# A change to a kernel

A Trainium2 kernel in raw Bass. Each change is traced through the code before it is run; then its result is given, and at the end why.

## The inputs

From the reference program:

~~~python
kernel_name = 'mk_adaln_d1_jaxref_r4_1d2b17'
_drawn_inputs = setup_inputs
def setup_inputs(seed: int=0):
    np.random.seed(seed)
    _w = jnp.asarray
    def _L0_attn_setup():
        import jax, jax.numpy as jnp
        import numpy as np
        HIDDEN = 1024
        HEAD_DIM = 128
        N_Q_HEADS = 32
        N_KV_HEADS = 8
        SLIDING_WINDOW = 256
        ROPE_THETA = 10000.0
        BATCH, SEQ = (1, 512)
        def _rope(t, pos):
            d = t.shape[-1]
            half = d // 2
            inv_freq = ROPE_THETA ** (-jnp.arange(half, dtype=jnp.float32) / half)
            ang = pos[:, None].astype(jnp.float32) * inv_freq[None, :]
            cos = jnp.cos(ang)[None, :, None, :]
            sin = jnp.sin(ang)[None, :, None, :]
            t1, t2 = (t[..., :half], t[..., half:])
            return jnp.concatenate([t1 * cos - t2 * sin, t1 * sin + t2 * cos], axis=-1)
        key = jax.random.key(seed)
        ks = jax.random.split(key, 5)
        w_scale = HIDDEN ** (-0.5)
        return {'x': jax.random.normal(ks[0], (BATCH, SEQ, HIDDEN), jnp.float32), 'wq': jax.random.normal(ks[1], (HIDDEN, N_Q_HEADS * HEAD_DIM), jnp.float32) * w_scale, 'wk': jax.random.normal(ks[2], (HIDDEN, N_KV_HEADS * HEAD_DIM), jnp.float32) * w_scale, 'wv': jax.random.normal(ks[3], (HIDDEN, N_KV_HEADS * HEAD_DIM), jnp.float32) * w_scale, 'wo': jax.random.normal(ks[4], (N_Q_HEADS * HEAD_DIM, HIDDEN), jnp.float32) * w_scale}
    _L0_attn_in = _L0_attn_setup()
    def _L0_ffn_setup():
        import jax, jax.numpy as jnp
        import numpy as np
        N_EXPERTS = 8
        TOP_K = 2
        D_MODEL = 1024
        RANK = 64
        key = jax.random.key(seed)
        k0, k1, k2, k3 = jax.random.split(key, 4)
        inputs = jax.random.normal(k0, (4, 512, D_MODEL), dtype=jnp.float32)
        gate_w = jax.random.normal(k1, (N_EXPERTS, D_MODEL), dtype=jnp.float32) * 0.02
        lora_A = jax.random.normal(k2, (N_EXPERTS, RANK, D_MODEL), dtype=jnp.float32) * 0.02
        lora_B = jax.random.normal(k3, (N_EXPERTS, D_MODEL, RANK), dtype=jnp.float32) * 0.02
        return {'inputs': inputs, 'gate_w': gate_w, 'lora_A': lora_A, 'lora_B': lora_B}
    _L0_ffn_in = _L0_ffn_setup()
    _L0_c = _w((lambda *s: np.random.randn(*s).astype(np.float32) * 0.05)(4, 1024))
    _L0_wmod = _w((lambda *s: np.random.randn(*s).astype(np.float32) * 0.05)(1024, 6 * 1024) * 1024 ** (-0.5))
    _d = {'L0_attn_x': _L0_attn_in['x'], 'L0_attn_wq': _L0_attn_in['wq'], 'L0_attn_wk': _L0_attn_in['wk'], 'L0_attn_wv': _L0_attn_in['wv'], 'L0_attn_wo': _L0_attn_in['wo'], 'L0_ffn_gate_w': _L0_ffn_in['gate_w'], 'L0_ffn_lora_A': _L0_ffn_in['lora_A'], 'L0_ffn_lora_B': _L0_ffn_in['lora_B'], 'L0_c': _L0_c, 'L0_wmod': _L0_wmod}
    _x0 = _d['L0_attn_x']
    _d['L0_attn_x'] = jax.random.normal(jax.random.fold_in(jax.random.key(seed), 1), (4, 512, 1024), dtype=_x0.dtype)
    del _x0
    return _d
def setup_inputs(seed=0):
    import zlib
    import numpy as np
    out = dict(_drawn_inputs(seed))
    spreads = {}
    factors = {'L0_ffn_gate_w': 3.524, 'L0_ffn_lora_A': 3.049, 'L0_ffn_lora_B': 3.055}
    for name, (base, spread) in spreads.items():
        noise = np.random.default_rng([zlib.crc32(name.encode()), seed]).standard_normal(out[name].shape)
        drawn = base * np.exp(spread * noise) if base else spread * noise
        out[name] = jnp.asarray(drawn.astype(out[name].dtype))
    for name, factor in factors.items():
        out[name] = (out[name] * factor).astype(out[name].dtype)
    return out
~~~

## The kernel

This version passes the check below. Parts that the changes do not touch are left out, as marked.

~~~python
from contextlib import ExitStack
import numpy as np
import concourse.bass as bass
from concourse import mybir
F32 = mybir.dt.float32
F32R = mybir.dt.float32r
U32 = mybir.dt.uint32
ALU = mybir.AluOpType
ACT = mybir.ActivationFunctionType
P = 128
BATCH, SEQ, D = 4, 512, 1024
HEADS, KV = 32, 8
GQ = HEADS // KV
HD = 128
WINDOW = 256
KT = D // P
QT = SEQ // P
UNITS = QT * GQ
SCALE = HD ** -0.5
EPS = 1e-5
E, R = 8, 64
ET = E * R // P
TILES = BATCH * QT
FAR = 3.0e38
NEG = -3.0e38
GROUPS = BATCH * KV
NC = 10
FAST_N = 256
LA = 3
LAG = 3
V_TURN = LA + 2
def key_tiles(i):
    return list(range(max(0, i - WINDOW // P), i + 1))
def constants():
# ... lines 35 to 42 left out
    return {
# ... lines 44 to 47 left out
        "iota": np.tile(np.arange(E, dtype=np.float32), (P, 1)),
    }
def adaln_block(nc, x, wq, wk, wv, wo, gate_w, lora_a, lora_b, c, wmod, cos, sin, mask, ident, iota, out):
    x_rows = x.rearrange("b s d -> (b s) d")
    out_rows = out.rearrange("b s d -> (b s) d")
    mod_d = nc.dram_tensor("mod_scratch", (6 * BATCH, D), F32, kind="Internal").ap()
    x1_d = nc.dram_tensor("x1_scratch", (BATCH * SEQ, D), F32, kind="Internal").ap()
    with ExitStack() as top:
        def sb(stack, name, shape, dt=F32):
            return stack.enter_context(nc.sbuf_tensor(name, shape, dt))
        def sem(name):
            return top.enter_context(nc.semaphore(name))
        bank = [top.enter_context(nc.psum_tensor(f"bank{i}", [P, 512], F32)) for i in range(8)]
        ident_t = sb(top, "ident_t", [P, P])
        modT = [sb(top, f"modT{l}", [P, BATCH, 2, KT]) for l in range(2)]
        modcur = sb(top, "modcur", [P, 1, 2, KT])
        barrier = sem("barrier")
        def plain(ins):
            return ins.wait_op(barrier, 5, "sem-ge")
        def phase_end(eng, k):
            eng.drain().then_inc(barrier, 1)
            eng.wait_ge(barrier, 5 * (k + 1))
        p0 = ExitStack()
        wm = [sb(p0, f"wm{i}", [P, KT, 512]) for i in range(2)]
        c_rows = sb(p0, "c_rows", [BATCH, D])
        c_sig = sb(p0, "c_sig", [BATCH, D])
        cT = sb(p0, "cT", [P, KT, BATCH])
        mrow = [sb(p0, f"mrow{i}", [BATCH, 512]) for i in range(2)]
        mabs = sb(p0, "mabs", [BATCH, 512])
        msgn = sb(p0, "msgn", [BATCH, 512])
        p0.close()
        NM = 6 * D // 512
        s_wm = [sem(f"s_wm{i}") for i in range(2)]
        s_c0 = sem("s_c0"); s_id = sem("s_id")
        s_sig = sem("s_sig"); s_v0 = sem("s_v0"); s_ct = sem("s_ct"); s_ctc = sem("s_ctc")
        s_mm0 = sem("s_mm0"); s_mr = sem("s_mr"); s_mt = sem("s_mt"); s_mc = sem("s_mc"); s_md = [sem("s_md0"), sem("s_md1")]
        def is_gate(j):
            return (j // 2) % 3 == 2
        def p0_sp(eng):
            eng.dma_start(ident_t[:], ident).then_inc(s_id, 16)
            eng.dma_start(c_rows[:], c).then_inc(s_c0, 16)
            for j in range(NM):
                if j >= 2:
                    eng.wait_ge(s_mm0, j - 1)
                eng.dma_start(wm[j % 2][:], wmod[:, j * 512:(j + 1) * 512].rearrange("(k p) n -> p k n", p=P)).then_inc(s_wm[j % 2], 16)
        def p0_act(eng):
            eng.wait_ge(s_c0, 16)
            eng.activation(c_sig[:], c_rows[:], ACT.Exp, scale=-1.0).then_inc(s_sig, 1)
            gates = 0
            for j in range(NM):
                eng.wait_ge(s_mm0, j + 1)
                if not is_gate(j):
                    if j >= 2 and not is_gate(j - 2):
                        eng.wait_ge(s_mt, sum(not is_gate(q) for q in range(j - 1)))
                    if j >= 2 and is_gate(j - 2):
                        eng.wait_ge(s_md[j % 2], 16 * sum(is_gate(q) for q in range(j % 2, j - 1, 2)))
                    eng.activation(mrow[j % 2][:], bank[j % 2][0:BATCH, :], ACT.Copy).then_inc(s_mr, 1)
                else:
                    eng.wait_ge(s_v0, v0_done[j])
                    q = j // 2 * BATCH
                    eng.dma_start(mod_d[q:q + BATCH, (j % 2) * 512:(j % 2 + 1) * 512], mrow[j % 2][:]).then_inc(s_md[j % 2], 16)
            for i in range(2):
                eng.wait_ge(s_md[i], 16 * sum(is_gate(q) for q in range(i, NM, 2)))
        v0_done, at = {}, 3
        for j in range(NM):
            at += 6 if is_gate(j) else 1
            v0_done[j] = at
        def p0_dve(eng):
            eng.wait_ge(s_sig, 1)
            eng.tensor_scalar(c_sig[:], c_sig[:], 1.0, None, ALU.add).then_inc(s_v0, 1)
            eng.wait_ge(s_v0, 1)
            eng.reciprocal(c_sig[:], c_sig[:]).then_inc(s_v0, 1)
            eng.wait_ge(s_v0, 2)
            eng.tensor_tensor(c_rows[:], c_rows[:], c_sig[:], ALU.mult).then_inc(s_v0, 1)
            eng.wait_ge(s_ct, 1)
            eng.tensor_copy(cT[:], bank[2][:, 0:KT * BATCH].rearrange("p (k b) -> p k b", b=BATCH)).then_inc(s_ctc, 1)
            turned = 0
            for j in range(NM):
                part, half = divmod(j, 2)
                if is_gate(j):
                    eng.wait_ge(s_mm0, j + 1)
                    if j >= 2 and not is_gate(j - 2):
                        eng.wait_ge(s_mt, turned)
                    v = v0_done[j] - 6
                    acc = bank[j % 2][0:BATCH, :]
                    steps = [
                        lambda: eng.tensor_scalar(mabs[:], acc, -1.0, None, ALU.mult),
                        lambda: eng.tensor_tensor(mabs[:], mabs[:], acc, ALU.max),
                        lambda: eng.tensor_scalar(mabs[:], mabs[:], 0.25, None, ALU.max),
                        lambda: eng.tensor_scalar(msgn[:], acc, 0.0, 2.0, ALU.is_ge, ALU.mult),
                        lambda: eng.tensor_scalar(msgn[:], msgn[:], -1.0, None, ALU.add),
                        lambda: eng.tensor_tensor(mrow[j % 2][:], msgn[:], mabs[:], ALU.mult),
                    ]
                    for n, step in enumerate(steps):
                        eng.wait_ge(s_v0, v + n)
                        step().then_inc(s_v0, 1)
                else:
                    turned += 1
                    eng.wait_ge(s_mt, turned)
                    src = bank[2 + turned % 2][:, 0:4 * BATCH].rearrange("p (k b) -> p b k", b=BATCH)
                    dst = modT[part // 3][:, :, part % 3, half * 4:half * 4 + 4]
                    eng.tensor_scalar(dst, src, float(part % 3), None, ALU.add).then_inc(s_v0, 1)
            eng.wait_ge(s_v0, v0_done[NM - 1])
        def p0_pe(eng):
            eng.wait_ge(s_id, 16)
            eng.wait_ge(s_v0, 3)
            for k in range(KT):
                m = eng.transpose(bank[2][:, k * BATCH:(k + 1) * BATCH], c_rows[:, k * P:(k + 1) * P], ident_t[0:BATCH, 0:BATCH])
            m.then_inc(s_ct, 1)
            eng.wait_ge(s_ctc, 1)
            turned = 0
            def turn(j):
                nonlocal turned
                if is_gate(j):
                    return
                turned += 1
                eng.wait_ge(s_mr, turned)
                if turned >= 3:
                    prev = [q for q in range(NM) if not is_gate(q)][turned - 3]
                    eng.wait_ge(s_v0, v0_done[prev])
                for k in range(4):
                    m = eng.transpose(bank[2 + turned % 2][:, k * BATCH:(k + 1) * BATCH], mrow[j % 2][:, k * P:(k + 1) * P],
                                      ident_t[0:BATCH, 0:BATCH])
                m.then_inc(s_mt, 1)
            for j in range(NM):
                eng.wait_ge(s_wm[j % 2], 16 * (j // 2 + 1))
                if j >= 2:
                    if is_gate(j - 2):
                        eng.wait_ge(s_v0, v0_done[j - 2])
                    else:
                        eng.wait_ge(s_mr, sum(not is_gate(q) for q in range(j - 1)))
                for k in range(KT):
                    m = eng.matmul(bank[j % 2][0:BATCH, :], cT[:, k, :], wm[j % 2][:, k, :], start=k == 0, stop=k == KT - 1)
                m.then_inc(s_mm0, 1)
                if j:
                    turn(j - 1)
            turn(NM - 1)
        p1 = ExitStack()
        def sl(pair, f):
            return tuple(f(t) for t in pair)
        def split_pair(stack, name, shape):
            return sb(stack, name + "_hi", shape, F32R), sb(stack, name + "_lo", shape, F32R)
        w_o = split_pair(p1, "w_o", [P, GQ, D])
        qo = split_pair(p1, "qo", [P, GQ, SEQ])
# ... lines 192 to 196 left out
        hT = split_pair(p1, "hT", [P, KT, SEQ])
# ... lines 198 to 200 left out
        rotated = [sb(p1, f"rotated{i}", [P, SEQ]) for i in range(2)]
# ... lines 202 to 214 left out
            xb = sb(a, "xb", [P, QT, D])
# ... lines 216 to 219 left out
        s_split = sem("s_split")
        s_proj = sem("s_proj")
        s_wo = sem("s_wo")
# ... lines 223 to 225 left out
        s_qk = sem("s_qk")
# ... lines 227 to 233 left out
        LN_STEPS = 3 * QT + 8
        s_wor = sem("s_wor")
# ... lines 236 to 247 left out
        def load_chunk(eng, slot, j, g):
            src, pat, kw = chunk_source(j, g)
            dst = stage[slot][:]
            if pat:
                dst = dst.rearrange(pat, **kw)
            eng.dma_start(dst, src).then_inc(s_stage[slot], 16)
        def p1_sp(eng):
            for t, src in ((cos_t, cos), (sin_t, sin), (mask_t, mask)):
                eng.dma_start(t[:], src).then_inc(s_cst, 16)
            load_chunk(eng, 0, 5, 0)
            with eng.Fori(0, GROUPS) as n:
                for j in range(NC):
                    eng.wait_ge(s_split, 10 * n + j + 1)
                    load_chunk(eng, (1 + j) % 2, j, (n + 1) % KV if j == 5 else n % KV)
        s_hi = sem("s_hi")
        def chunk(j):
            slot = (1 + j) % 2
# ... lines 265 to 276 left out
        def act_chunk(eng, n, j):
            slot, dst, src = chunk(j)
            if j == 0:
                eng.wait_ge(s_proj, 6 * n + 1)
            elif j == 5:
                eng.wait_ge(s_proj, 6 * n + 2)
            elif j == 6:
                eng.wait_ge(s_wo, 8 * n + 1)
            eng.wait_ge(s_stage[slot], 16 * (5 * n + (1 + j) // 2 + 1))
            eng.activation(dst[0], src, ACT.Copy).then_inc(s_hi, 1)
        def pool_chunk(eng, n, j):
            slot, dst, src = chunk(j)
            eng.wait_ge(s_hi, 10 * n + j + 2)
            eng.tensor_tensor(dst[1], src, dst[0].bitcast(F32), ALU.subtract).then_inc(s_split, 1)
        def first_chunk(eng, pool):
            slot, dst, src = chunk(5)
            if pool:
                eng.wait_ge(s_hi, 1)
                eng.tensor_tensor(dst[1], src, dst[0].bitcast(F32), ALU.subtract).then_inc(s_split, 1)
            else:
                eng.wait_ge(s_stage[slot], 16)
                eng.activation(dst[0], src, ACT.Copy).then_inc(s_hi, 1)
        def p1_pool(eng):
            eng.sem_inc(s_split, 1)
            first_chunk(eng, True)
            with eng.Fori(0, GROUPS) as n:
                for j in range(NC):
                    pool_chunk(eng, n, j)
        def mm3(eng, o, st, mv_, start, stop):
            eng.matmul(o, st[0], mv_[0], start=start, stop=False)
            eng.matmul(o, st[0], mv_[1], start=False, stop=False)
            return eng.matmul(o, st[1], mv_[0], start=False, stop=stop)
        def pe_project(eng, n, name, w, cols, bk, waits):
            bank_free(eng, n, name)
            for k in range(KT):
                if k in waits:
                    eng.wait_ge(*waits[k])
                m = mm3(eng, bank[bk][:], sl(w, lambda t: t[:, k, cols]), sl(hT, lambda t: t[:, k, :]), k == 0, k == KT - 1)
            m.then_inc(s_proj, 1)
        SBANK = [bank[2], bank[3], bank[4]]
        def pe_wo(eng, n, half):
            t, c = divmod(half, 2)
            if half == 0:
                eng.wait_ge(s_split, 10 * n + 12)
            if c == 0:
                eng.wait_ge(s_ol, QT * n + t + 1)
            if half >= 3:
                eng.wait_ge(s_wor, 8 * n + half - 1)
            for h in range(GQ):
                m = mm3(eng, SBANK[half % 3][:], sl(qo, lambda q: q[:, h, t * P:(t + 1) * P]),
                        sl(w_o, lambda w: w[:, h, c * 512:(c + 1) * 512]), h == 0, h == GQ - 1)
            m.then_inc(s_wo, 1)
        OBANK = [bank[7], bank[1]]
        def pe_scores(eng, n, u):
            i, h = divmod(u, GQ)
            kts = key_tiles(i)
            if i == 0:
                eng.wait_ge(s_qk, 5 * n + 2 + h)
            if u >= 3:
                eng.wait_ge(s_msk, UNITS * n + u - 2)
            cols = max(P * len(kts), FAST_N)
            mm3(eng, SBANK[u % 3][:, 0:cols], sl(qo, lambda q: q[:, h, i * P:(i + 1) * P]),
                sl(kt_, lambda k: k[:, kts[0] * P:kts[0] * P + cols]), True, True).then_inc(s_S, 1)
        def pe_turn(eng, n, u):
            eng.wait_ge(s_nrm[u % GQ], QT * n + u // GQ + 1)
# ... lines 342 to 346 left out
        def pe_values(eng, n, i):
            eng.wait_ge(s_ptl, UNITS * n + GQ * (i + 1))
            if i == 0:
                eng.wait_ge(s_v, n + 2)
            elif i >= 2:
                eng.wait_ge(s_ol, QT * n + i - 1)
# ... lines 353 to 356 left out
        K_AT = (1, 2, 3, 4, 5, 6, 13, 14)
        def pe_attention(eng, n, next_k):
            for u in range(UNITS):
                if u + LA < UNITS:
                    pe_scores(eng, n, u + LA)
                if next_k and u in K_AT:
                    k = K_AT.index(u)
                    if k == 0:
                        eng.wait_ge(s_split, 10 * n + 8)
                    m = mm3(eng, bank[0][:], sl(w_k, lambda t: t[:, k, :]), sl(hT, lambda t: t[:, k, :]), k == 0, k == KT - 1)
                    if k == KT - 1:
                        m.then_inc(s_proj, 1)
                pe_turn(eng, n, u)
                if u == 1:
                    eng.wait_ge(s_act, 7 * n + 6)
                    for t in range(QT):
                        m = eng.transpose(bank[7][:, t * P:(t + 1) * P], swapped[1][:, t * P:(t + 1) * P], ident_t[:])
                    m.then_inc(s_vt, 1)
                if u % GQ == 1 and GQ < u < UNITS - GQ:
                    pe_values(eng, n, u // GQ - 1)
            for i in (QT - 2, QT - 1):
                pe_values(eng, n, i)
        def pe_first_k(eng, n, b):
            eng.wait_ge(s_wor, 8 * n + 1)
            eng.wait_ge(s_split, 10 * n + 2)
            for k in range(KT):
                eng.wait_ge(s_h, KT * b + k + 1)
                m = mm3(eng, bank[0][:], sl(w_k, lambda t: t[:, k, :]), sl(hT, lambda t: t[:, k, :]), k == 0, k == KT - 1)
            m.then_inc(s_proj, 1)
        def pe_qv(eng, n):
            for h in range(GQ):
                waits = {2 * q: (s_split, 10 * n + 4 + q) for q in range(4)} if h == 0 else {}
                pe_project(eng, n, f"Q{h}", w_q, slice(h * HD, (h + 1) * HD), 1 - h % 2, waits)
            eng.wait_ge(s_wor, 8 * n + 1)
            for u in range(LA):
                pe_scores(eng, n, u)
            pe_project(eng, n, "V", w_v, slice(0, HD), 1, {})
        def pe_ln_turn(eng, b1):
            for k in range(KT):
                if k == 0:
                    eng.wait_ge(s_xn, QT * b1 + QT)
                if k >= 2:
                    eng.wait_ge(s_lna, KT * b1 + k - 1)
                for t in range(QT):
                    m = eng.transpose(bank[5 + k % 2][:, t * P:(t + 1) * P], xb[:, t, k * P:(k + 1) * P], ident_t[:])
                m.then_inc(s_lnT, 1)
        def p1_pe(eng):
            eng.sem_inc(s_proj, 1)
            eng.sem_inc(s_wo, 1)
            pe_ln_turn(eng, 0)
            with eng.Fori(0, BATCH) as b:
                pe_first_k(eng, KV * b, b)
                pe_qv(eng, KV * b)
                with eng.Fori(1, KV) as g:
                    n = b * KV + g
                    pe_attention(eng, n - 1, True)
                    for half in range(8):
                        pe_wo(eng, n - 1, half)
                    pe_qv(eng, n)
                n = b * KV + (KV - 1)
                pe_attention(eng, n, False)
                for half in range(6):
                    pe_wo(eng, n, half)
                pe_ln_turn(eng, b + 1)
                for half in range(6, 8):
                    pe_wo(eng, n, half)
        OUT_STEP = {GQ * i + GQ + 1 + LAG: i for i in range(QT - 2)}
        def act_rope(eng, n, r):
            slot = r % 2
            eng.wait_ge(s_dve, 5 * n + r + 1)
# ... lines 427 to 430 left out
            eng.activation(swapped[slot][0:half, :], bk[half:HD, :], ACT.Copy)
            eng.activation(swapped[slot][half:HD, :], bk[0:half, :], ACT.Copy).then_inc(s_act, 1)
            if r:
                act_chunk(eng, n, 5 + r)
            dst = kt_[0][:] if r == 0 else qo[0][:, r - 1, :]
            eng.wait_ge(s_ra, 5 * n + r + 1)
            eng.activation(dst, rotated[slot][:], ACT.Copy).then_inc(s_rh, 1)
        def act_project(eng, n):
            for j in (0, 1):
                act_chunk(eng, n, j)
            act_rope(eng, n, 0)
            for j in (2, 3, 4, 5):
                act_chunk(eng, n, j)
            for r in range(1, 1 + GQ):
                act_rope(eng, n, r)
        def act_attention(eng, n, b):
            for s in range(UNITS + LAG):
                if s == LA:
                    eng.wait_ge(s_proj, 6 * n + 7)
                    eng.wait_ge(s_qk, 5 * n + 4)
                    eng.activation(swapped[1][:], bank[1][:], ACT.Copy).then_inc(s_act, 1)
                if s == V_TURN:
                    eng.wait_ge(s_vt, n + 1)
                    eng.activation(v_[0][:], bank[7][:].rearrange("p (t d) -> p t d", d=HD), ACT.Copy).then_inc(s_act, 1)
                u = s - LAG
                if 0 <= u < UNITS:
                    i, h = divmod(u, GQ)
                    eng.wait_ge(s_T, UNITS * n + u + 1)
                    if h == 0 and i >= 2:
                        eng.wait_ge(s_pv, QT * n + i - 1)
                    if u == 0:
                        eng.wait_ge(s_x1, 16 * QT * b + 16)
                    nk = len(key_tiles(i))
                    eng.activation(pT[i % 2][0][:, 0:nk, h * P:(h + 1) * P],
                                   bank[5 + u % 2][:, 0:nk * P].rearrange("p (b q) -> p b q", q=P), ACT.Copy).then_inc(s_pth, 1)
                if s < UNITS:
                    w = P * len(key_tiles(s // GQ))
                    tile = prob[:, s % GQ, 0:w]
                    eng.wait_ge(s_msk, UNITS * n + s + 1)
                    eng.activation(tile, tile, ACT.Exp, bias=nbias[:, s:s + 1], scale=-1.0,
                                   accum_out=rowsum[:, s:s + 1]).then_inc(s_exp, 1)
                if s in OUT_STEP:
                    act_outputs(eng, n, OUT_STEP[s])
            for i in (QT - 2, QT - 1):
                act_outputs(eng, n, i)
        def act_outputs(eng, n, i):
            eng.wait_ge(s_pv, QT * n + i + 1)
            eng.activation(qo[0][:, :, i * P:(i + 1) * P], OBANK[i % 2][:].rearrange("p (h q) -> p h q", q=P), ACT.Copy).then_inc(s_oh, 1)
        def act_load_x(eng, b, tiles):
            for t in tiles:
                eng.dma_start(xb[:, t, :], x_rows[bass.ds(b * SEQ + t * P, P), :]).then_inc(s_xb[t], 16)
        def act_ln(eng, b1):
            eng.wait_ge(s_ln, LN_STEPS * b1 + LN_VAR)
            eng.activation(lnv[:, 1, :], lnv[:, 0, :], ACT.Sqrt).then_inc(s_sq, 1)
            for k in range(KT):
                eng.wait_ge(s_lnT, KT * b1 + k + 1)
                if k == 0:
                    eng.wait_ge(s_mc1, b1 + 1)
                if k >= 2:
                    eng.wait_ge(s_h, KT * b1 + k - 1)
                eng.activation(rotated[k % 2][:], bank[5 + k % 2][:], ACT.Identity, bias=modcur[:, 0, 0, k:k + 1],
                               scale=modcur[:, 0, 1, k:k + 1]).then_inc(s_lna, 1)
                eng.wait_ge(s_lna, KT * b1 + k + 1)
                eng.activation(hT[0][:, k, :], rotated[k % 2][:], ACT.Copy).then_inc(s_lnh, 1)
        def p1_act(eng):
            eng.sem_inc(s_x1, 16)
            act_load_x(eng, 0, range(QT))
            first_chunk(eng, False)
            act_ln(eng, 0)
            with eng.Fori(0, BATCH) as b:
                act_project(eng, KV * b)
                with eng.Fori(1, KV) as g:
                    n = b * KV + g
                    act_attention(eng, n - 1, b)
                    act_project(eng, n)
                n = b * KV + (KV - 1)
                act_attention(eng, n, b)
                act_load_x(eng, (b + 1) % BATCH, range(QT))
                eng.dma_start(ga_t[:], mod_d[bass.ds(2 * BATCH + b, 1), :].broadcast_to([P, D])).then_inc(s_ga, 16)
                act_ln(eng, b + 1)
                act_load_x(eng, b, range(QT))
                for t in range(QT):
                    eng.wait_ge(s_fin, 2 * QT * b + 2 * t + 2)
                    eng.dma_start(x1_d[bass.ds(b * SEQ + t * P, P), :], xb[:, t, :]).then_inc(s_x1, 16)
            eng.wait_ge(s_x1, 16 * TILES + 16)
        LN_VAR = 3 * QT + 1
        def dve_rope(eng, n, r):
            slot = r % 2
            bk = bank[0 if r % 2 == 0 else 1]
            eng.wait_ge(s_proj, 6 * n + 2 + r)
            eng.tensor_tensor(rotated[slot][:], bk[:], cos_t[:], ALU.mult).then_inc(s_dve, 1)
            eng.wait_ge(s_act, 7 * n + r + 1)
            eng.tensor_tensor(swapped[slot][:], swapped[slot][:], sin_t[:], ALU.mult).then_inc(s_rs, 1)
            eng.wait_ge(s_rs, 5 * n + r + 1)
            eng.wait_ge(s_dve, 5 * n + r + 1)
            eng.tensor_tensor(rotated[slot][:], rotated[slot][:], swapped[slot][:], ALU.add).then_inc(s_ra, 1)
            eng.wait_ge(s_rh, 5 * n + r + 1)
            eng.wait_ge(s_ra, 5 * n + r + 1)
            hi, lo = (kt_[0][:], kt_[1][:]) if r == 0 else (qo[0][:, r - 1, :], qo[1][:, r - 1, :])
            eng.tensor_tensor(lo, rotated[slot][:], hi.bitcast(F32), ALU.subtract).then_inc(s_qk, 1)
        def dve_wo(eng, n, half):
            t, cc = divmod(half, 2)
            eng.wait_ge(s_wo, 8 * n + half + 2)
            a = acc[:, t, cc * 512:(cc + 1) * 512]
            eng.tensor_tensor(a, SBANK[half % 3][:], a, ALU.add).then_inc(s_wor, 1)
        def dve_outputs(eng, n, i):
            eng.wait_ge(s_oh, QT * n + i + 1)
            o = OBANK[i % 2][:].rearrange("p (h q) -> p h q", q=P)
            eng.tensor_tensor(qo[1][:, :, i * P:(i + 1) * P], o, qo[0][:, :, i * P:(i + 1) * P].bitcast(F32),
                              ALU.subtract).then_inc(s_ol, 1)
        def dve_attention(eng, n):
            for s in range(UNITS + LAG):
# ... lines 543 to 550 left out
                if 0 <= u < UNITS:
# ... lines 552 to 555 left out
                    eng.tensor_tensor(lo, bank[5 + u % 2][:, 0:nk * P].rearrange("p (b q) -> p b q", q=P), hi.bitcast(F32),
                                      ALU.subtract).then_inc(s_ptl, 1)
                if 1 <= s < UNITS + 1:
                    eng.wait_ge(s_exp, UNITS * n + s)
                    eng.reciprocal(rrow[:, s - 1:s], rowsum[:, s - 1:s]).then_inc(s_rl, 1)
                    eng.wait_ge(s_rl, UNITS * n + s)
                    tile = prob[:, (s - 1) % GQ, 0:P * len(key_tiles((s - 1) // GQ))]
                    eng.tensor_scalar(tile, tile, rrow[:, s - 1:s], None, ALU.mult).then_inc(s_nrm[(s - 1) % GQ], 1)
                if s == V_TURN:
                    eng.wait_ge(s_act, 7 * n + 7)
                    eng.tensor_tensor(v_[1][:], bank[7][:].rearrange("p (t d) -> p t d", d=HD), v_[0][:].bitcast(F32),
                                      ALU.subtract).then_inc(s_v, 1)
                if s - 1 in OUT_STEP:
                    dve_outputs(eng, n, OUT_STEP[s - 1])
            for i in (QT - 2, QT - 1):
                dve_outputs(eng, n, i)
        def ln_ops(eng, xt, st, mv_, lv, steps, base, semaphore, ntile, wait_x, wait_sq, fill):
            cnt = [0]
            def do(ins):
                cnt[0] += 1
                ins.then_inc(semaphore, 1)
            def after():
                eng.wait_ge(semaphore, base + cnt[0])
            for t in range(ntile):
                wait_x(t)
                do(plain(eng.bn_stats(st[:, t, 0, :], xt(t)[:, 0:512])))
                do(eng.bn_stats(st[:, t, 1, :], xt(t)[:, 512:1024]))
                after()
                do(plain(eng.bn_aggr(mv_[:, t, :], st[:, t, :, :].rearrange("p a s -> p (a s)"))))
                fill(t)
            after()
            do(eng.tensor_scalar(lv[:, 0, :], mv_[:, :, 1], EPS, None, ALU.add))
            wait_sq()
            do(eng.reciprocal(lv[:, 1, :], lv[:, 1, :])); after()
            do(eng.tensor_tensor(lv[:, 2, :], lv[:, 1, :], lv[:, 1, :], ALU.mult)); after()
            do(eng.tensor_tensor(lv[:, 2, :], lv[:, 2, :], lv[:, 0, :], ALU.mult)); after()
            do(eng.tensor_scalar(lv[:, 2, :], lv[:, 2, :], -0.5, 1.5, ALU.mult, ALU.add)); after()
            do(eng.tensor_tensor(lv[:, 3, :], lv[:, 2, :], lv[:, 1, :], ALU.mult)); after()
            do(eng.tensor_scalar(lv[:, 4, :], mv_[:, :, 0], -1.0, None, ALU.mult)); after()
            do(eng.tensor_tensor(lv[:, 5, :], lv[:, 4, :], lv[:, 3, :], ALU.mult)); after()
            assert cnt[0] == steps, cnt
        def dve_ln(eng, b1, b, xloads, fill, fill2):
            eng.tensor_copy(modcur[:, 0, :, :], modT[0][:, bass.ds(b, 1), :, :].rearrange("p o s k -> p (o s) k")).then_inc(s_mc1, 1)
            ln_ops(eng, lambda t: xb[:, t, :], stats, mv, lnv, LN_STEPS, LN_STEPS * b1, s_ln, QT,
                   lambda t: eng.wait_ge(s_xb[t], 16 * xloads), lambda: eng.wait_ge(s_sq, b1 + 1), fill)
            for t in range(QT):
                eng.tensor_scalar(xb[:, t, :], xb[:, t, :], lnv[:, 3, t:t + 1], lnv[:, 5, t:t + 1], ALU.mult, ALU.add).then_inc(s_xn, 1)
            fill2()
            for k in range(KT):
                eng.wait_ge(s_lnh, KT * b1 + k + 1)
                eng.tensor_tensor(hT[1][:, k, :], rotated[k % 2][:], hT[0][:, k, :].bitcast(F32), ALU.subtract).then_inc(s_h, 1)
        def p1_dve(eng):
            eng.sem_inc(s_v, 1)
            eng.sem_inc(s_wor, 1)
            eng.memset(acc[:], 0.0).then_inc(s_acc0, 1)
            eng.wait_ge(s_cst, 48)
            dve_ln(eng, 0, 0, 1, lambda t: None, lambda: None)
            with eng.Fori(0, BATCH) as b:
                for r in range(1 + GQ):
                    dve_rope(eng, KV * b, r)
                with eng.Fori(1, KV) as g:
                    n = b * KV + g
                    dve_attention(eng, n - 1)
                    eng.wait_ge(s_acc0, b + 1)
                    dve_wo(eng, n - 1, 0)
                    dve_rope(eng, n, 0)
                    for half in range(1, 8):
                        dve_wo(eng, n - 1, half)
                    for r in range(1, 1 + GQ):
                        dve_rope(eng, n, r)
                n = b * KV + (KV - 1)
                dve_attention(eng, n)
                def fill2():
                    dve_wo(eng, n, 4)
                    dve_wo(eng, n, 5)
                dve_ln(eng, b + 1, (b + 1) % BATCH, 2 * b + 2, lambda t: dve_wo(eng, n, t), fill2)
                dve_wo(eng, n, 6)
                dve_wo(eng, n, 7)
                eng.wait_ge(s_ga, 16 * b + 16)
                eng.wait_ge(s_wor, 8 * n + 9)
                for t in range(QT):
                    eng.tensor_tensor(acc[:, t, :], acc[:, t, :], ga_t[:], ALU.mult).then_inc(s_fin, 1)
                    eng.wait_ge(s_fin, 2 * QT * b + 2 * t + 1)
                    eng.wait_ge(s_xb[t], 16 * (2 * b + 3))
                    eng.tensor_tensor(xb[:, t, :], xb[:, t, :], acc[:, t, :], ALU.add).then_inc(s_fin, 1)
                eng.wait_ge(s_fin, 2 * QT * b + 2 * QT)
                eng.memset(acc[:], 0.0).then_inc(s_acc0, 1)
        p2 = ExitStack()
        SLOTS = 4
        def tile_slot(buf, t):
            return buf[:, bass.ds(t % SLOTS, 1), :].rearrange("p o d -> p (o d)")
# ... lines 647 to 681 left out
        NTURN = KT + 2 * ET + 1
        LN2_STEPS = 3 + 8
        GATE = 9
# ... lines 685 to 692 left out
        def p2_sp(eng):
            eng.wait_ge(s_proj, 6 * GROUPS + 1)
            eng.dma_start(a_in[:], lora_a.rearrange("(c e) r d -> (e r) c d", e=2)).then_inc(t_in, 16)
            for e in range(E):
                eng.dma_start(b_in[:, :, e, :], lora_b[e].rearrange("(k p) r -> p k r", p=P)).then_inc(t_in, 16)
            eng.dma_start(g_in[:], gate_w).then_inc(t_in, 16)
            eng.dma_start(iota_t[:], iota).then_inc(t_in, 16)
        def p2_sp_tiles(eng):
            eng.sem_inc(t_out, 16)
            for t in range(3):
                if t == 2:
                    eng.wait_ge(t_x1[0], 16)
                    eng.wait_ge(t_gb[0], 16)
                p2_load(eng, t, t % 2)
            def body(t, slot, ld):
                eng.wait_ge(t_x1[slot], 16 * ld)
                eng.wait_ge(t_gb[slot], 16 * ld)
                p2_load(eng, t + 2, slot)
                p2_store(eng, t - 1)
            tile_pairs(eng, body)
            for t in (TILES - 2, TILES - 1):
                p2_store(eng, t)
            for s in (t_x1[0], t_gb[0]):
                eng.wait_ge(s, 16 * (TILES // 2 + 1))
            eng.wait_ge(t_out, 16 * TILES + 16)
        T_IN = 16 * (3 + E)
        def p2_load(eng, t, slot):
            eng.dma_start(tile_slot(x1, t), x1_d[bass.ds(t % TILES * P, P), :]).then_inc(t_x1[slot], 16)
            eng.dma_start(tile_slot(gb, t), mod_d[bass.ds(5 * BATCH + t % TILES // QT, 1), :].broadcast_to([P, D])).then_inc(t_gb[slot], 16)
# ... lines 722 to 751 left out
        def p2_act(eng):
            for n, (src, dst, w) in enumerate(turned_weights()):
                eng.wait_ge(t_T, n + 1)
                eng.activation(dst[0], bank[n % 2][:, 0:w * len(src)], ACT.Copy).then_inc(t_hi, 1)
            p2_act_ln(eng, 0, 0)
            p2_act_h(eng, 0, 0)
            p2_act_ln(eng, 1, 1)
            p2_act_mid(eng, 0)
            p2_act_h(eng, 1, 1)
            p2_act_u(eng, 0)
            def body(t, slot, ld):
                p2_act_ln(eng, t + 1, 1 - slot)
                p2_act_mid(eng, t)
                p2_act_h(eng, t + 1, 1 - slot)
                p2_act_u(eng, t)
            tile_pairs(eng, body)
            t = TILES - 1
            p2_act_mid(eng, t)
            p2_act_u(eng, t)
# ... lines 771 to 784 left out
            def do(ins):
                cnt[0] += 1
                ins.then_inc(t_gate, 1)
                eng.wait_ge(t_gate, base + cnt[0])
# ... lines 789 to 827 left out
        def p2_pool(eng):
            p2_pool_h(eng, 0, 0)
            p2_pool_h(eng, 1, 1)
            def body(t, slot, ld):
                p2_pool_h(eng, t + 1, 1 - slot)
                p2_pool_y(eng, t - 1, 1 - slot, ld if slot == 1 else ld - 1)
            tile_pairs(eng, body)
            p2_pool_y(eng, TILES - 2, 0, TILES // 2)
            p2_pool_y(eng, TILES - 1, 1, TILES // 2)
        def p2_dve(eng):
            for n, (src, dst, w) in enumerate(turned_weights()):
                eng.wait_ge(t_hi, n + 1)
                eng.tensor_tensor(dst[1], bank[n % 2][:, 0:w * len(src)], dst[0].bitcast(F32), ALU.subtract).then_inc(t_lo, 1)
            eng.wait_ge(t_in, T_IN)
            p2_dve_ln(eng, 0, 0, 1)
            p2_dve_ln(eng, 1, 1, 1)
            p2_dve_gate(eng, 0)
            p2_dve_u(eng, 0)
            def body(t, slot, ld):
                p2_dve_ln(eng, t + 1, 1 - slot, ld + (1 if slot == 1 else 0))
                p2_dve_gate(eng, t)
                p2_dve_y(eng, t - 1, 1 - slot, ld if slot == 1 else ld - 1)
                p2_dve_u(eng, t)
            tile_pairs(eng, body)
            t = TILES - 1
            p2_dve_gate(eng, t)
            p2_dve_y(eng, t - 1, 0, TILES // 2)
            p2_dve_u(eng, t)
            p2_dve_y(eng, t, 1, TILES // 2)
        def p2_pe(eng):
# ... lines 858 to 865 left out
            def turn(t):
                eng.wait_ge(t_xn, t + 1)
                if not (isinstance(t, int) and t == 0):
                    eng.wait_ge(t_aff, 2 * t)
                for half in range(2):
                    for k in range(4 * half, 4 * half + 4):
                        m = eng.transpose(bank[6 + half][:, (k % 4) * P:(k % 4 + 1) * P], xn2[:, k * P:(k + 1) * P], ident_t[:])
                    m.then_inc(t_hT, 1)
            def up(t, slot):
# ... lines 875 to 881 left out
                for k in range(KT):
                    if k == KT // 2:
                        eng.wait_ge(t_lg, t + 1)
                        plain(eng.transpose(bank[3][:, 0:E], lgT[:], ident_t[0:E, 0:E])).then_inc(t_GT, 1)
                    m = mm3(eng, bank[2][:], sl(h2[slot], lambda h: h[:, k, :]), sl(aT, lambda a: a[:, k, :]), k == 0, k == KT - 1)
                m.then_inc(t_U, 1)
# ... lines 888 to 912 left out
            down(TILES - 2)
            turn_u(TILES - 1)
            down(TILES - 1)
        block = top.enter_context(nc.Block())
        @block.sync
        def _(eng):
            p0_sp(eng); phase_end(eng, 0)
            p1_sp(eng)
            for i, s in enumerate(s_stage):
                eng.wait_ge(s, 16 * (5 * GROUPS + 1 - i))
            p2_sp(eng)
            phase_end(eng, 1)
            p2_sp_tiles(eng)
        @block.gpsimd
        def _(eng):
            phase_end(eng, 0)
            p1_pool(eng); phase_end(eng, 1)
            p2_pool(eng)
        @block.scalar
        def _(eng):
            p0_act(eng); phase_end(eng, 0)
            p1_act(eng); phase_end(eng, 1)
            p2_act(eng)
        @block.vector
        def _(eng):
            p0_dve(eng); phase_end(eng, 0)
            p1_dve(eng); phase_end(eng, 1)
            for s, credit in ((t_h2, 1), (t_us, 1), (t_ul, 1), (t_UT, 1), (t_y, 2)):
                eng.sem_inc(s, credit)
            p2_dve(eng)
        @block.tensor
        def _(eng):
            p0_pe(eng); phase_end(eng, 0)
            p1_pe(eng); phase_end(eng, 1)
            p2_pe(eng)
_INS = {"L0_attn_x": "x", "L0_attn_wq": "wq", "L0_attn_wk": "wk", "L0_attn_wv": "wv", "L0_attn_wo": "wo",
        "L0_ffn_gate_w": "gate_w", "L0_ffn_lora_A": "lora_a", "L0_ffn_lora_B": "lora_b", "L0_c": "c", "L0_wmod": "wmod"}
def kernel(**inputs):
    from concourse import bacc
    from concourse.bass_utils import run_bass_kernel_spmd
# ... lines 953 to 955 left out
    for name, a in given.items():
        arrays[f"in_{name}"] = a
        args[name] = nc.dram_tensor(f"in_{name}", a.shape, mybir.dt.from_np(a.dtype), kind="ExternalInput").ap()
    args["out"] = nc.dram_tensor("out", (BATCH, SEQ, D), F32, kind="ExternalOutput").ap()
# ... lines 960 to 963 left out
~~~

## The check

Each version is built for the chip and then run in the instruction-level simulator with its race detector on. The run must end, and the outputs must be finite and agree with the reference within bounds. A version can fail by a data race, a semaphore race, a deadlock, NaN or inf, wrong values, a read of memory that it has not written, or a refusal by the build. The simulator fills memory that was never written with NaN and refuses most reads of bytes that still belong to an earlier tile.

## Change 1, to the kernel above

~~~diff
--- before.py
+++ after.py
@@ -62,11 +62,12 @@
         modT = [sb(top, f"modT{l}", [P, BATCH, 2, KT]) for l in range(2)]
         modcur = sb(top, "modcur", [P, 1, 2, KT])
         barrier = sem("barrier")
+        s_id = sem("s_id")
         def plain(ins):
-            return ins.wait_op(barrier, 5, "sem-ge")
-        def phase_end(eng, k):
+            return ins.wait_op(s_id, 16, "sem-ge")
+        def attention_end(eng):
             eng.drain().then_inc(barrier, 1)
-            eng.wait_ge(barrier, 5 * (k + 1))
+            eng.wait_ge(barrier, 5)
         p0 = ExitStack()
         wm = [sb(p0, f"wm{i}", [P, KT, 512]) for i in range(2)]
         c_rows = sb(p0, "c_rows", [BATCH, D])
@@ -77,8 +78,9 @@
         msgn = sb(p0, "msgn", [BATCH, 512])
         p0.close()
         NM = 6 * D // 512
+        LN_AT = NM - KT
         s_wm = [sem(f"s_wm{i}") for i in range(2)]
-        s_c0 = sem("s_c0"); s_id = sem("s_id")
+        s_c0 = sem("s_c0")
         s_sig = sem("s_sig"); s_v0 = sem("s_v0"); s_ct = sem("s_ct"); s_ctc = sem("s_ctc")
         s_mm0 = sem("s_mm0"); s_mr = sem("s_mr"); s_mt = sem("s_mt"); s_mc = sem("s_mc"); s_md = [sem("s_md0"), sem("s_md1")]
         def is_gate(j):
@@ -87,13 +89,15 @@
             eng.dma_start(ident_t[:], ident).then_inc(s_id, 16)
             eng.dma_start(c_rows[:], c).then_inc(s_c0, 16)
             for j in range(NM):
+                if j == 2:
+                    first_loads(eng)
                 if j >= 2:
                     eng.wait_ge(s_mm0, j - 1)
                 eng.dma_start(wm[j % 2][:], wmod[:, j * 512:(j + 1) * 512].rearrange("(k p) n -> p k n", p=P)).then_inc(s_wm[j % 2], 16)
         def p0_act(eng):
             eng.wait_ge(s_c0, 16)
             eng.activation(c_sig[:], c_rows[:], ACT.Exp, scale=-1.0).then_inc(s_sig, 1)
-            gates = 0
+            first_chunk(eng, False)
             for j in range(NM):
                 eng.wait_ge(s_mm0, j + 1)
                 if not is_gate(j):
@@ -106,8 +110,10 @@
                     eng.wait_ge(s_v0, v0_done[j])
                     q = j // 2 * BATCH
                     eng.dma_start(mod_d[q:q + BATCH, (j % 2) * 512:(j % 2 + 1) * 512], mrow[j % 2][:]).then_inc(s_md[j % 2], 16)
-            for i in range(2):
-                eng.wait_ge(s_md[i], 16 * sum(is_gate(q) for q in range(i, NM, 2)))
+                if j == 3:
+                    act_ln_sqrt(eng, 0)
+                if j >= LN_AT:
+                    act_ln_chunk(eng, 0, j - LN_AT)
         v0_done, at = {}, 3
         for j in range(NM):
             at += 6 if is_gate(j) else 1
@@ -123,6 +129,10 @@
             eng.tensor_copy(cT[:], bank[2][:, 0:KT * BATCH].rearrange("p (k b) -> p k b", b=BATCH)).then_inc(s_ctc, 1)
             turned = 0
             for j in range(NM):
+                if j == 3:
+                    dve_ln_stats(eng, 0, 1, lambda t: None)
+                if j == LN_AT:
+                    dve_ln_normalise(eng, 0)
                 part, half = divmod(j, 2)
                 if is_gate(j):
                     eng.wait_ge(s_mm0, j + 1)
@@ -147,6 +157,11 @@
                     src = bank[2 + turned % 2][:, 0:4 * BATCH].rearrange("p (k b) -> p b k", b=BATCH)
                     dst = modT[part // 3][:, :, part % 3, half * 4:half * 4 + 4]
                     eng.tensor_scalar(dst, src, float(part % 3), None, ALU.add).then_inc(s_v0, 1)
+                if j == 3:
+                    eng.wait_ge(s_v0, v0_done[3])
+                    dve_ln_mod(eng, 0)
+                if j >= LN_AT:
+                    dve_ln_chunk(eng, 0, j - LN_AT)
             eng.wait_ge(s_v0, v0_done[NM - 1])
         def p0_pe(eng):
             eng.wait_ge(s_id, 16)
@@ -181,7 +196,10 @@
                 m.then_inc(s_mm0, 1)
                 if j:
                     turn(j - 1)
+                if j >= LN_AT:
+                    pe_ln_chunk(eng, 0, j - LN_AT)
             turn(NM - 1)
+            eng.wait_ge(s_v0, v0_done[NM - 2])
         p1 = ExitStack()
         def sl(pair, f):
             return tuple(f(t) for t in pair)
@@ -251,10 +269,11 @@
             if pat:
                 dst = dst.rearrange(pat, **kw)
             eng.dma_start(dst, src).then_inc(s_stage[slot], 16)
-        def p1_sp(eng):
+        def first_loads(eng):
             for t, src in ((cos_t, cos), (sin_t, sin), (mask_t, mask)):
                 eng.dma_start(t[:], src).then_inc(s_cst, 16)
             load_chunk(eng, 0, 5, 0)
+        def p1_sp(eng):
             with eng.Fori(0, GROUPS) as n:
                 for j in range(NC):
                     eng.wait_ge(s_split, 10 * n + j + 1)
@@ -297,7 +316,6 @@
                 eng.wait_ge(s_stage[slot], 16)
                 eng.activation(dst[0], src, ACT.Copy).then_inc(s_hi, 1)
         def p1_pool(eng):
-            eng.sem_inc(s_split, 1)
             first_chunk(eng, True)
             with eng.Fori(0, GROUPS) as n:
                 for j in range(NC):
@@ -391,21 +409,18 @@
             for u in range(LA):
                 pe_scores(eng, n, u)
             pe_project(eng, n, "V", w_v, slice(0, HD), 1, {})
-        def pe_ln_turn(eng, b1):
-            for k in range(KT):
-                if k == 0:
-                    eng.wait_ge(s_xn, QT * b1 + QT)
-                if k >= 2:
-                    eng.wait_ge(s_lna, KT * b1 + k - 1)
-                for t in range(QT):
-                    m = eng.transpose(bank[5 + k % 2][:, t * P:(t + 1) * P], xb[:, t, k * P:(k + 1) * P], ident_t[:])
-                m.then_inc(s_lnT, 1)
+        def pe_ln_chunk(eng, b1, k):
+            if k == 0:
+                eng.wait_ge(s_xn, QT * b1 + QT)
+            if k >= 2:
+                eng.wait_ge(s_lna, KT * b1 + k - 1)
+            for t in range(QT):
+                m = eng.transpose(bank[5 + k % 2][:, t * P:(t + 1) * P], xb[:, t, k * P:(k + 1) * P], ident_t[:])
+            m.then_inc(s_lnT, 1)
         def p1_pe(eng):
-            eng.sem_inc(s_proj, 1)
-            eng.sem_inc(s_wo, 1)
-            pe_ln_turn(eng, 0)
             with eng.Fori(0, BATCH) as b:
                 pe_first_k(eng, KV * b, b)
+                eng.wait_ge(s_v0, v0_done[NM - 1])
                 pe_qv(eng, KV * b)
                 with eng.Fori(1, KV) as g:
                     n = b * KV + g
@@ -417,7 +432,8 @@
                 pe_attention(eng, n, False)
                 for half in range(6):
                     pe_wo(eng, n, half)
-                pe_ln_turn(eng, b + 1)
+                for k in range(KT):
+                    pe_ln_chunk(eng, b + 1, k)
                 for half in range(6, 8):
                     pe_wo(eng, n, half)
         OUT_STEP = {GQ * i + GQ + 1 + LAG: i for i in range(QT - 2)}
@@ -479,24 +495,20 @@
         def act_load_x(eng, b, tiles):
             for t in tiles:
                 eng.dma_start(xb[:, t, :], x_rows[bass.ds(b * SEQ + t * P, P), :]).then_inc(s_xb[t], 16)
-        def act_ln(eng, b1):
+        def act_ln_sqrt(eng, b1):
             eng.wait_ge(s_ln, LN_STEPS * b1 + LN_VAR)
             eng.activation(lnv[:, 1, :], lnv[:, 0, :], ACT.Sqrt).then_inc(s_sq, 1)
-            for k in range(KT):
-                eng.wait_ge(s_lnT, KT * b1 + k + 1)
-                if k == 0:
-                    eng.wait_ge(s_mc1, b1 + 1)
-                if k >= 2:
-                    eng.wait_ge(s_h, KT * b1 + k - 1)
-                eng.activation(rotated[k % 2][:], bank[5 + k % 2][:], ACT.Identity, bias=modcur[:, 0, 0, k:k + 1],
-                               scale=modcur[:, 0, 1, k:k + 1]).then_inc(s_lna, 1)
-                eng.wait_ge(s_lna, KT * b1 + k + 1)
-                eng.activation(hT[0][:, k, :], rotated[k % 2][:], ACT.Copy).then_inc(s_lnh, 1)
+        def act_ln_chunk(eng, b1, k):
+            eng.wait_ge(s_lnT, KT * b1 + k + 1)
+            if k == 0:
+                eng.wait_ge(s_mc1, b1 + 1)
+            if k >= 2:
+                eng.wait_ge(s_h, KT * b1 + k - 1)
+            eng.activation(rotated[k % 2][:], bank[5 + k % 2][:], ACT.Identity, bias=modcur[:, 0, 0, k:k + 1],
+                           scale=modcur[:, 0, 1, k:k + 1]).then_inc(s_lna, 1)
+            eng.wait_ge(s_lna, KT * b1 + k + 1)
+            eng.activation(hT[0][:, k, :], rotated[k % 2][:], ACT.Copy).then_inc(s_lnh, 1)
         def p1_act(eng):
-            eng.sem_inc(s_x1, 16)
-            act_load_x(eng, 0, range(QT))
-            first_chunk(eng, False)
-            act_ln(eng, 0)
             with eng.Fori(0, BATCH) as b:
                 act_project(eng, KV * b)
                 with eng.Fori(1, KV) as g:
@@ -506,8 +518,12 @@
                 n = b * KV + (KV - 1)
                 act_attention(eng, n, b)
                 act_load_x(eng, (b + 1) % BATCH, range(QT))
+                for i in range(2):
+                    eng.wait_ge(s_md[i], 16 * sum(is_gate(q) for q in range(i, NM, 2)))
                 eng.dma_start(ga_t[:], mod_d[bass.ds(2 * BATCH + b, 1), :].broadcast_to([P, D])).then_inc(s_ga, 16)
-                act_ln(eng, b + 1)
+                act_ln_sqrt(eng, b + 1)
+                for k in range(KT):
+                    act_ln_chunk(eng, b + 1, k)
                 act_load_x(eng, b, range(QT))
                 for t in range(QT):
                     eng.wait_ge(s_fin, 2 * QT * b + 2 * t + 2)
@@ -594,22 +610,20 @@
             do(eng.tensor_scalar(lv[:, 4, :], mv_[:, :, 0], -1.0, None, ALU.mult)); after()
             do(eng.tensor_tensor(lv[:, 5, :], lv[:, 4, :], lv[:, 3, :], ALU.mult)); after()
             assert cnt[0] == steps, cnt
-        def dve_ln(eng, b1, b, xloads, fill, fill2):
+        def dve_ln_mod(eng, b):
             eng.tensor_copy(modcur[:, 0, :, :], modT[0][:, bass.ds(b, 1), :, :].rearrange("p o s k -> p (o s) k")).then_inc(s_mc1, 1)
+        def dve_ln_stats(eng, b1, xloads, fill):
             ln_ops(eng, lambda t: xb[:, t, :], stats, mv, lnv, LN_STEPS, LN_STEPS * b1, s_ln, QT,
                    lambda t: eng.wait_ge(s_xb[t], 16 * xloads), lambda: eng.wait_ge(s_sq, b1 + 1), fill)
+        def dve_ln_normalise(eng, b1):
             for t in range(QT):
                 eng.tensor_scalar(xb[:, t, :], xb[:, t, :], lnv[:, 3, t:t + 1], lnv[:, 5, t:t + 1], ALU.mult, ALU.add).then_inc(s_xn, 1)
-            fill2()
-            for k in range(KT):
-                eng.wait_ge(s_lnh, KT * b1 + k + 1)
-                eng.tensor_tensor(hT[1][:, k, :], rotated[k % 2][:], hT[0][:, k, :].bitcast(F32), ALU.subtract).then_inc(s_h, 1)
+        def dve_ln_chunk(eng, b1, k):
+            eng.wait_ge(s_lnh, KT * b1 + k + 1)
+            eng.tensor_tensor(hT[1][:, k, :], rotated[k % 2][:], hT[0][:, k, :].bitcast(F32), ALU.subtract).then_inc(s_h, 1)
         def p1_dve(eng):
-            eng.sem_inc(s_v, 1)
-            eng.sem_inc(s_wor, 1)
             eng.memset(acc[:], 0.0).then_inc(s_acc0, 1)
             eng.wait_ge(s_cst, 48)
-            dve_ln(eng, 0, 0, 1, lambda t: None, lambda: None)
             with eng.Fori(0, BATCH) as b:
                 for r in range(1 + GQ):
                     dve_rope(eng, KV * b, r)
@@ -625,10 +639,13 @@
                         dve_rope(eng, n, r)
                 n = b * KV + (KV - 1)
                 dve_attention(eng, n)
-                def fill2():
-                    dve_wo(eng, n, 4)
-                    dve_wo(eng, n, 5)
-                dve_ln(eng, b + 1, (b + 1) % BATCH, 2 * b + 2, lambda t: dve_wo(eng, n, t), fill2)
+                dve_ln_mod(eng, (b + 1) % BATCH)
+                dve_ln_stats(eng, b + 1, 2 * b + 2, lambda t: dve_wo(eng, n, t))
+                dve_ln_normalise(eng, b + 1)
+                dve_wo(eng, n, 4)
+                dve_wo(eng, n, 5)
+                for k in range(KT):
+                    dve_ln_chunk(eng, b + 1, k)
                 dve_wo(eng, n, 6)
                 dve_wo(eng, n, 7)
                 eng.wait_ge(s_ga, 16 * b + 16)
@@ -916,34 +933,40 @@
         block = top.enter_context(nc.Block())
         @block.sync
         def _(eng):
-            p0_sp(eng); phase_end(eng, 0)
+            p0_sp(eng)
             p1_sp(eng)
             for i, s in enumerate(s_stage):
                 eng.wait_ge(s, 16 * (5 * GROUPS + 1 - i))
             p2_sp(eng)
-            phase_end(eng, 1)
+            attention_end(eng)
             p2_sp_tiles(eng)
         @block.gpsimd
         def _(eng):
-            phase_end(eng, 0)
-            p1_pool(eng); phase_end(eng, 1)
+            eng.sem_inc(s_split, 1)
+            p1_pool(eng); attention_end(eng)
             p2_pool(eng)
         @block.scalar
         def _(eng):
-            p0_act(eng); phase_end(eng, 0)
-            p1_act(eng); phase_end(eng, 1)
+            eng.sem_inc(s_x1, 16)
+            act_load_x(eng, 0, range(QT))
+            p0_act(eng)
+            p1_act(eng); attention_end(eng)
             p2_act(eng)
         @block.vector
         def _(eng):
-            p0_dve(eng); phase_end(eng, 0)
-            p1_dve(eng); phase_end(eng, 1)
+            eng.sem_inc(s_v, 1)
+            eng.sem_inc(s_wor, 1)
+            p0_dve(eng)
+            p1_dve(eng); attention_end(eng)
             for s, credit in ((t_h2, 1), (t_us, 1), (t_ul, 1), (t_UT, 1), (t_y, 2)):
                 eng.sem_inc(s, credit)
             p2_dve(eng)
         @block.tensor
         def _(eng):
-            p0_pe(eng); phase_end(eng, 0)
-            p1_pe(eng); phase_end(eng, 1)
+            eng.sem_inc(s_proj, 1)
+            eng.sem_inc(s_wo, 1)
+            p0_pe(eng)
+            p1_pe(eng); attention_end(eng)
             p2_pe(eng)
 _INS = {"L0_attn_x": "x", "L0_attn_wq": "wq", "L0_attn_wk": "wk", "L0_attn_wv": "wv", "L0_attn_wo": "wo",
         "L0_ffn_gate_w": "gate_w", "L0_ffn_lora_A": "lora_a", "L0_ffn_lora_B": "lora_b", "L0_c": "c", "L0_wmod": "wmod"}
~~~

### Trace

1. The diff, hunk by hunk.
- `s_id` moves up; `plain` waits on `s_id` at 16 instead of `barrier` at 5; `phase_end` becomes `attention_end`, one barrier at 5.
- `LN_AT = NM - KT` = 4.
- `p0_sp` calls `first_loads` at j == 2 (cos, sin, mask, stage slot 0).
- `p0_act` gains `first_chunk`, the sqrt after j = 3 and LN chunks 0 to 7 at j = 4 to 11; its closing `s_md` waits go.
- `p0_dve` gains stats and modcur copy at j = 3, normalise at j = 4, chunks at j = 4 to 11.
- `p0_pe` gains LN transposes into banks 5 and 6, and a last wait on `v0_done[NM - 2]`.
- `p1_*` lose the first LN and the credits; `p1_pe` gains a wait on `v0_done[NM - 1]`; LN helpers are cut into pieces; `p1_act` waits on `s_md` before the `ga_t` load.
- The block bodies lose the first barrier; credits move to the front.

2. `plain`. `s_id` rises once, by the identity DMA, to 16, and is never cleared. Later uses, up to phase 2, are met. Its single source makes the wait unambiguous.

3. Does the interleaved LN deadlock? DVE at j = 3 runs the stats before waiting for turn 4. The stats need `s_xb[t]` at 16 (ACT loads issued first) and `s_sq`. ACT reaches its sqrt after j = 3, which needs `s_mm0` 4 and `s_mt` 2. PE at j = 3 needs `s_mr` 2 and then turn(2) needs `s_mr` 3 and `v0_done[0]` = 4, both done by then. So the sqrt runs once `s_ln` is 13. DVE then waits `s_mt` 4; turn(3) is in PE's j = 4 pass, ahead of `pe_ln_chunk(0)`, which needs `s_xn` 4. DVE normalises at its own j = 4, so PE is not holding what DVE needs.

4. Middle trip, j = 6. PE waits `v0_done[4]` = 13, multiplies, skips turn(5), runs chunk 2 after `s_lna` 1. ACT writes mrow (`s_mr` 5), then chunk 2 needs `s_lnT` 3 and `s_h` 1, given by DVE at j = 4. DVE at j = 6 waits `s_mt` 5 from turn(6) in PE's j = 7 pass, which needs `s_mr` 5. Last trip, j = 11: PE chunk 7 needs `s_lna` 6 from ACT's j = 9; ACT chunk 7 needs `s_h` 6 from DVE's j = 9, which waits on turn(9) in PE's j = 10. No cycle.

5. Modcur. Its source `modT[0]` is filled by j = 0 to 3; `eng.wait_ge(s_v0, v0_done[3])`, value 7, stands before the copy. ACT reads it only after `s_mc1` 1. Gate 4 then waits `s_v0` at 13 - 6 = 7; the LN counts on `s_ln`, so `v0_done` holds.

6. PSUM without the barrier. Phase 0 uses banks 0 to 3; LN uses 5 and 6. `pe_first_k` writes bank 0, last read by DVE at gate 10: closed by `eng.wait_ge(s_v0, v0_done[NM - 2])`. Q0 goes to bank 1 and scores to 2, 3, 4: gate 11 and the bank 2 and 3 reads are covered by `v0_done[NM - 1]` before `pe_qv`. These accesses are ordered.

7. SBUF without the barrier. `p0.close()` stands right after the phase 0 allocations, so phase 1 tensors take over their space. Counting from the base of that space: wm0 0 to 16 KiB, wm1 16 to 32, c_rows 32 to 36, c_sig 36 to 40, cT 40 to 40.125, mrow0 40.125 to 42.125, mrow1 42.125 to 44.125, mabs to 46.125, msgn to 48.125. Phase 1 begins with `w_o`, two halves of 4*1024*4 = 16 KiB, 0 to 32, then `qo`, two halves of 4*512*4 = 8 KiB: `qo[0]` 32 to 40, `qo[1]` 40 to 48. The removed barrier was what separated all these names, so each pair needs a new order.

8. `w_o` over wm. ACT writes `w_o[0]` in chunk 6, after its own `eng.wait_ge(s_mm0, j + 1)` reached 12, so every matmul reading wm is done, and with it every load PE waited for. Pool writes `w_o[1]` after `s_hi` from ACT, so that order carries over.

9. `qo[0]` over c_rows and c_sig. Their last readers are the c transposes; `s_ct`, then `s_ctc`, precede every matmul ACT saw. Ordered.

10. `qo[1]` over cT, mrow, mabs and msgn. DVE writes `qo[1][:, 0, :]` (40 to 42 KiB) in `dve_rope` for n = 0, r = 1. cT's readers are done: DVE waited `s_mm0` 12 at gate 11. mabs and msgn are DVE's own, with `v0_done[NM - 1]` waited for. The mrow readers are the transposes and the gate stores
`eng.dma_start(mod_d[...], mrow[j % 2][:]).then_inc(s_md[j % 2], 16)`.
The stores for j = 10 and 11 read mrow0 and mrow1.

11. Who waits for these two stores before DVE overwrites the bytes? In `p0_act` the `s_md` wait needs a non-gate j with a gate two before, that is j = 6 and 7 only, for gates 4 and 5 (16 each). The closing wait for 32 on each semaphore was removed. Its new place in `p1_act` follows `act_attention(eng, n, b)` for n = 7. `dve_rope` waits on `s_proj`, `s_act`, `s_rs`, `s_dve`, `s_rh` and `s_ra`, none of which a store increments.

12. Does ACT's program order supply the missing edge, since `s_act` and `s_rh` come from ACT after the stores are issued? It supplies issue only: the Trainium skill's DMA page says that completion is shown by the full semaphore increment, and the ACT engine goes on meanwhile. The drain that followed the old wait is gone too. Later DMAs do not help: the stage loads are on SP and their semaphores say nothing of these stores. A store of 4 rows of 2 KiB would normally be over long before Q0 is projected, so values probably survive, yet nothing orders the read against the write.

13. The overlap in bytes: mrow0 at 40.125 to 42.125 KiB on partitions 0 to 3 meets `qo[1]` head 0 (40 to 42) and head 1 (42 to 44); mrow1 meets heads 1 and 2. `dve_rope` writes all 128 partitions. So r = 1, 2 and 3 of group 0 each write over a store's source.

14. Remaining places. The tail of msgn (128 bytes from 48 KiB) meets a tensor of the left-out allocation lines; not judged. `mod_d` rows read into `ga_t` come after the moved `s_md` waits at 32. `s_split`, `s_proj`, `s_wo`, `s_v`, `s_wor` and `s_x1` get their credits on the same engines as before. `hT` is written in phase 0 but lies past `qo`. Lines 427 to 430 of `act_rope` and `bank_free` are left out; the printed lines put no `s_md` wait on the path.

15. Weighing. Deadlock, PSUM and wm reuse close. What stays open is the unordered pair: the gate stores reading mrow against DVE's writes to `qo[1]` in the first rope steps. It is present on every schedule as a missing edge, and the race detector should report it. Wrong values would need a very slow store. The forecast is a data race.

Verdict before the run: it fails with a data race (chance of passing: 17 in 100).

### Result

The version failed with a data race.

~~~text
RaceCondition: Single-core race (core 0)
WRITE(qo_lo) without proper synchronization with prior op READ(mrow0) that updates s_md0 to 32, but this WRITE only waited on s_md0 >= 16. The prior op is SDMA packets on HWDGE queue of Activation (qActDynamicHW) engines 0,1,2,3 (#6 on engine 0).
Prior Instruction I-535 : ACT DMACopy wait:S[s_v0]>=29 out=[dt.float32@mod_scratch_set+20480:[[1024, 4], [1, 512]]] in=[dt.float32@mrow0_set:[[512, 4], [1, 512]]] queue=qActDynamicHW mode=Copy oob_is_err=True cce_op=AluOpType.bypass single_packet=False ant_dge_precooked=True  update:S[s_md0]+=16
Current Instruction I-1527 : DVE TensorTensor wait:S[s_ra]>=R[DVE_tmp_1520] out=[dt.float32r@qo_lo_set:[[2048, 128], [1, 512]]] in=[dt.float32@rotated1_set:[[512, 128], [1, 512]], dt.float32@qo_hi_set:[[2048, 128], [1, 512]]] op=AluOpType.subtract  update:S[s_qk]++1
~~~

## Trying a fix

Steps 11 to 13 found this: store I-535 (j = 10) reads mrow0 and takes s_md0 to 32, while DVE's I-1527 writes qo_lo knowing only 16. DVE must hold 32 before its first rope, for s_md1 and mrow1 too. Waiting there leaves ACT free.

~~~diff
--- before.py
+++ after.py
@@ -625,4 +625,6 @@
             eng.memset(acc[:], 0.0).then_inc(s_acc0, 1)
             eng.wait_ge(s_cst, 48)
+            for i in range(2):
+                eng.wait_ge(s_md[i], 16 * sum(is_gate(q) for q in range(i, NM, 2)))
             with eng.Fori(0, BATCH) as b:
                 for r in range(1 + GQ):
~~~

Gates 4 and 10 raise s_md0 to 32, gates 5 and 11 raise s_md1 to 32, so DVE's waits follow both last reads of mrow before any write of qo_lo. ACT issues those stores after v0_done values DVE has already given, so no cycle arises. The ga_t wait on ACT stays. The remaining risk is another reuse pair in the left-out allocations, such as the tail of msgn, which this first report may have hidden. Chance of passing: 83 in 100.

The patched version passed the check.

In the simulator the pass shows no other race behind the first report, such as one under msgn's tail; the patched version was not run on a chip. The patch cures the fault. "DVE must hold 32 before its first rope" is too strong: r = 0 writes `kt_[1]`, so waits between r = 0 and r = 1 would serve. The patch also orders the first rope after the stores, which the fault does not require.

## Why change 1 failed

The deciding rule, that a DMA's data has landed only at its full semaphore increment, comes from the Trainium skill's DMA page. Before the change, the closing `s_md` waits in `p0_act`, followed by `phase_end(eng, 0)`, kept every engine out of phase 1 until the stores had landed. A chip has the same hazard: a late store could put rope data in `mod_d`. That is likely rare and was not run.

The trace in hindsight. Steps 7 and 10 to 13 decided it: the overlap in bytes, the moved `s_md` waits, and ACT order giving issue only.

Step 9 is wrong in one detail: the c transposes read `c_rows` only, and the last reader of `c_sig` is DVE's multiplication into `c_rows`. PE waits for that multiplication with `eng.wait_ge(s_v0, 3)` before the transposes, so the order that the step claims still holds.

Step 7's offsets assume consecutive allocation in the printed order; the run confirms the overlap of `mrow0` with `qo_lo` but not every offset. Step 14 left `act_rope`, `bank_free` and the tensor under msgn's tail open on unprinted lines; the patched version's simulator pass shows no fault there. The interleaving found free of deadlock in steps 3 and 4 also stands in the patched version.

To carry over. When a phase barrier is removed and later tensors reuse the earlier phase's space, find for each DMA that may still read or write an old buffer a wait on its full completion count that precedes the first overwrite. The wait may stand on the overwriting engine itself, or on another engine whose later signal the overwriting engine waits for.
